# A change to a kernel

A Trainium2 kernel in raw Bass. Each change is traced through the code before it is run; then its result is given, and at the end why.

## The inputs

The reference program's inputs, by name, type and shape:

~~~text
x: float32 [4, 96, 56, 56]
L0_conv_w_qkv: float32 [144, 96]
L0_conv_w_proj: float32 [96, 48]
L0_conv_b_proj: float32 [96]
L1_conv_w_in: float32 [384, 96]
L1_conv_conv_w: float32 [192, 1, 3, 3]
L1_conv_conv_b: float32 [192]
L1_conv_x_proj_weight: float32 [8, 38, 192]
L1_conv_dt_projs_weight: float32 [8, 192, 6]
L1_conv_dt_projs_bias: float32 [8, 192]
L1_conv_A_logs: float32 [1536, 16]
L1_conv_Ds: float32 [1536]
L1_conv_ln_w: float32 [192]
L1_conv_ln_b: float32 [192]
L1_conv_w_out: float32 [96, 192]
L2_conv_w1: float32 [192, 96]
L2_conv_b1: float32 [192]
L2_conv_w2: float32 [96, 192]
L2_conv_b2: float32 [96]
L2_conv_ln_w: float32 [96]
L2_conv_ln_b: float32 [96]
L3_conv_in_proj_w: float32 [384, 96]
L3_conv_conv_w: float32 [192, 1, 3, 3]
L3_conv_conv_b: float32 [192]
L3_conv_x_proj_w: float32 [4, 38, 192]
L3_conv_dt_proj_w: float32 [4, 192, 6]
L3_conv_dt_proj_b: float32 [4, 192]
L3_conv_A_log: float32 [4, 192, 16]
L3_conv_Ds: float32 [4, 192]
L3_conv_ln_g: float32 [192]
L3_conv_ln_b: float32 [192]
L3_conv_c1_w: float32 [384, 192, 1, 1]
L3_conv_c1_b: float32 [384]
L3_conv_bn1_g: float32 [384]
L3_conv_bn1_b: float32 [384]
L3_conv_bn1_m: float32 [384]
L3_conv_bn1_v: float32 [384]
L3_conv_c2_w: float32 [384, 1, 3, 3]
L3_conv_c2_b: float32 [384]
L3_conv_bn2_g: float32 [384]
L3_conv_bn2_b: float32 [384]
L3_conv_bn2_m: float32 [384]
L3_conv_bn2_v: float32 [384]
L3_conv_c3_w: float32 [96, 384, 1, 1]
L3_conv_c3_b: float32 [96]
L3_conv_se1_w: float32 [48, 96]
L3_conv_se1_b: float32 [48]
L3_conv_se2_w: float32 [96, 48]
L3_conv_se2_b: float32 [96]
~~~

## The kernel

This version passes the check below. Parts that the changes do not touch are left out, as marked.

~~~python
from contextlib import ExitStack
import numpy as np
import concourse.bass as bass
from concourse import mybir
F32 = mybir.dt.float32
BF16 = mybir.dt.bfloat16
ALU = mybir.AluOpType
ACT = mybir.ActivationFunctionType
AX = mybir.AxisListType
H = W = 56
L = H * W
T = 448
NT = L // T
# ... lines 14 to 17 left out
        self.nc, self.D, self.names = nc, D, 0
        self.PS = ctx.enter_context(nc.psum_tensor("PS", [128, 8, 512], F32))
# ... lines 20 to 57 left out
def prologue(chip, ctx, D):
# ... lines 59 to 65 left out
    with ExitStack() as c2:
# ... lines 67 to 85 left out
        def none(e):
            pass
# ... lines 88 to 112 left out
def prep_at(n):
# ... lines 114 to 117 left out
    if at < 14:
        return ("sum", b + 1, at // 2) if at % 2 == 0 else None
# ... lines 120 to 128 left out
def ring_uses():
    n, freed = {}, {"act": 0, "dve": 0}
    def use(by, *key):
        n[key] = len(n), by, freed[by]
        freed[by] += 1
# ... lines 134 to 154 left out
def attention(chip, K, D, src, dst, scr):
    PS = chip.PS
# ... lines 157 to 159 left out
    with ExitStack() as ctx:
# ... lines 161 to 191 left out
        scaled, summed = sems("scaled"), sems("summed")
# ... lines 193 to 201 left out
        def pe(e):
# ... lines 203 to 220 left out
            def values(b, i):
                room("v", b, i)
                for j, t in enumerate(range(*V_PAIRS[i])):
# ... lines 224 to 253 left out
            def pv(m):
# ... lines 255 to 262 left out
                for i, t in enumerate(slot_tiles(pi)):
# ... lines 264 to 283 left out
            for n in range(NSTEP):
# ... lines 285 to 290 left out
                for i, t in enumerate(slot_tiles(at % 13)):
# ... lines 292 to 303 left out
                if item:
# ... lines 305 to 307 left out
                    elif what == "qk":
                        qk(b, i)
                    elif what == "v":
# ... lines 311 to 315 left out
                elif m >= 0 and m % 13 == 12:
# ... lines 317 to 320 left out
        def act(e):
# ... lines 322 to 339 left out
            def root(b):
                e.wait_ge(full, filled("root", b, 0))
                e.activation(r_, PS[0:C, bank("root", b, 0), 0:1], ACT.Sqrt,
# ... lines 343 to 365 left out
            def rows(j):
                q0 = KT[row_tiles(j)[0]][0]
                n = sum(KT[t][1] for t in row_tiles(j))
# ... lines 369 to 398 left out
            for n in range(NSTEP):
# ... lines 400 to 411 left out
                if item:
                    what, b, i = item
                    if what == "sum":
                        add_up(b, i)
                    elif what == "mean":
                        mean(b)
                    elif what == "square":
                        square(b, i)
                    elif what == "root":
                        root(b)
                    elif what == "qk":
                        high(b, i)
                    elif what == "v":
# ... lines 425 to 432 left out
        def dve(e):
# ... lines 434 to 439 left out
            def negative(j, k):
# ... lines 441 to 451 left out
                elif k == 2:
                    e.scalar_tensor_tensor(out=mr2[:, c], in0=mr[:, c], scalar=-1.0, in1=nm[:, c, 0], op0=ALU.mult,
                                           op1=ALU.subtract).then_inc(neg, 1)
                elif k == 3:
# ... lines 456 to 502 left out
        def pool(e):
# ... lines 504 to 512 left out
            def finish(g, qc):
# ... lines 514 to 518 left out
                e.tensor_tensor(o, o, rb[:, cols], ALU.mult).then_inc(scaled, 1)
                if h == 0 and qc == 0:
                    e.wait_ge(x_ld[b % 2], 16 * (b // 2 + 1))
                e.wait_ge(scaled, NT * g + qc + 1)
# ... lines 523 to 541 left out
        def sp(e):
# ... lines 543 to 550 left out
            def stack(g):
# ... lines 552 to 557 left out
                for j, (a, c) in enumerate([(0, 0), (0, 1), (1, 0), (1, 1), (0, 2), (2, 0)]):
# ... lines 559 to 561 left out
            def denominators(g):
# ... lines 563 to 572 left out
                if g:
                    e.wait_ge(scaled, NT * g)
# ... lines 575 to 624 left out
def mirrored(off, dims, ro, rd):
    back = lambda o, ds: o + sum((k - 1) * s for s, k in ds)
# ... lines 627 to 635 left out
def taps(e, acc, pad, cw, c, t, done, group):
    o = rows8(acc)
# ... lines 638 to 646 left out
class SplitTaps:
# ... lines 648 to 660 left out
    def pool(self, e, g, acc):
        for j in range(1, 9):
# ... lines 663 to 666 left out
            e.tensor_tensor(acc, self.tmp[:, (n - 1) % self.RING, :] if j == 1 else acc, self.tmp[:, n % self.RING, :],
# ... lines 668 to 674 left out
def front(chip, K, D, lay, pair, src, xc, zd, yacc, S):
    PS, pre, w = chip.PS, lay.pre, lay.width
    groups = {who: [(c, t) for c in range(3) for t in range(NT) if FRONT_TAPS[c][t] == who] for who in "DGP"}
    tiles = [("x", t, c) for c in range(3) for t in range(NT)]
    for n, (t, c) in enumerate((t, c) for t in range(NT) for c in range(3, 6)):
# ... lines 680 to 682 left out
    with ExitStack() as ctx:
# ... lines 684 to 707 left out
        def pe(e):
# ... lines 709 to 719 left out
            for n, (kind, t, c) in enumerate(tiles):
# ... lines 721 to 735 left out
        def act(e):
            def drain(n):
# ... lines 738 to 741 left out
                elif kind == "x":
# ... lines 743 to 751 left out
            def finish(who, g):
                c, t = groups[who][g]
                if who == "D":
# ... lines 755 to 760 left out
            for i in range(2):
# ... lines 762 to 765 left out
                e.activation(r, PS[0:C, 6 + i, 0:1], ACT.Sqrt, bias=K["eps5"][0:C, :]).then_inc(gn_act, 1)
# ... lines 767 to 770 left out
            for m in range(9 * len(groups["G"])):
                g, j = divmod(m, 9)
                c, t = groups["G"][g]
# ... lines 774 to 782 left out
                for who, k in where.get(m, []):
                    finish(who, k)
            for who, k in where.get("last", []):
                finish(who, k)
        def dve(e):
# ... lines 788 to 811 left out
            for g, (c, t) in enumerate(groups["D"]):
# ... lines 813 to 816 left out
        def pool(e):
# ... lines 818 to 823 left out
            for g in range(len(groups["G"])):
                if g >= 2:
                    e.wait_ge(ready, finished_after(groups, "G", g - 2))
                split.pool(e, g, pacc[:, g % 2, :])
            if lay.dup:
                e.wait_ge(ready, len(groups["D"]) + len(groups["G"]))
# ... lines 830 to 832 left out
        def sp(e):
# ... lines 834 to 841 left out
            for n, (kind, t, c) in enumerate(tiles):
# ... lines 843 to 850 left out
def finishes(groups):
    out, last = {}, 9 * len(groups["G"]) - 1
    for who, late in (("D", 6), ("G", 4)):
        for g in range(len(groups[who])):
            m = (last + 1) * (g + 1) // len(groups[who]) + late
            out.setdefault(m if m <= last else "last", []).append((who, g))
    return out
def finished_after(groups, who, g):
    where, n = finishes(groups), 0
    for m in list(range(9 * len(groups["G"]))) + ["last"]:
        for k in where.get(m, []):
            n += 1
            if k == (who, g):
                return n
NHC, NTR, NH = 3, 3, 3
def scans(chip, K, D, lay, pair, xc, yacc, bcd, S):
    PS, pre, w = chip.PS, lay.pre, lay.width
# ... lines 868 to 887 left out
    def use(q, what, c=0):
# ... lines 889 to 893 left out
    with ExitStack() as ctx:
# ... lines 895 to 945 left out
        def pe(e):
# ... lines 947 to 987 left out
            def prepare(q, r):
# ... lines 989 to 991 left out
                elif r in (first + 1, first + 2):
                    pre_delta(q, r - first - 1)
                elif r == 6 and not ratio:
                    pre_delta(q, 2)
                elif r == 9 and not ratio:
                    total(q, 0)
            def prepare_late(q, r):
                if ratio and r == 7:
                    pre_delta(q, 2)
                elif ratio and 10 <= r < 13:
                    total(q, r - 10)
                elif not ratio and r in (10, 12):
                    total(q, r // 2 - 4)
            def gather_n(g):
                q, nn = divmod(g, 16)
                for c in range(3):
# ... lines 1008 to 1011 left out
                    elif c == on_dve(g):
# ... lines 1013 to 1015 left out
            def seed(q, c):
# ... lines 1017 to 1019 left out
                for i, p in enumerate(pieces(order, jj, w)):
# ... lines 1021 to 1039 left out
        def act(e):
# ... lines 1041 to 1114 left out
            def weight(u):
# ... lines 1116 to 1120 left out
                elif u >= NW:
# ... lines 1122 to 1187 left out
        def dve(e):
# ... lines 1189 to 1206 left out
            def prepare(q, s):
                if ratio and s == 30:
                    one_less(q)
                elif s in AFTER:
# ... lines 1211 to 1234 left out
            def scan(g, c):
# ... lines 1236 to 1243 left out
                elif g == 0 and c < 2:
# ... lines 1245 to 1252 left out
                elif c >= on_dve(g) and g >= NH:
# ... lines 1254 to 1322 left out
        def pool(e):
# ... lines 1324 to 1336 left out
            def prepare(q, r):
                if ratio and 1 <= r < 4:
                    gather(q, r - 1)
                elif ratio and 11 <= r < 14:
                    inputs(q, r - 11)
            def input1(g):
# ... lines 1343 to 1347 left out
                elif g >= NTR:
# ... lines 1349 to 1386 left out
                e.dma_start(dw[:, s], D[pre + "dw"][k]).then_inc(xp_ld[s], 16)
            def put_rows(q):
                if q >= 2:
                    e.wait_ge(t_done, 16 * (q - 1))
                e.wait_ge(x_free, use(q, "proj") + 1)
                for i in range(2):
                    e.dma_start(bcd[q % 2, :, i, :], rows[32 * i:32 * i + 32, :]).then_inc(rows_out, 16)
            def spread(g):
                q, nn = divmod(g, 16)
                if nn == 0:
                    e.wait_ge(rows_out, 32 * (q + 1))
                if g >= NBS:
                    e.wait_ge(t_done, g - NBS + 1)
                    e.wait_ge(h_done, products_before(g - NBS + 1))
                    e.wait_ge(hp_done, g - NBS + 1)
                for m in range(2):
                    e.dma_start(BC[64 * m:64 * m + 64, g % NBS],
                                bcd[q % 2, 16 * m + nn:16 * m + nn + 1].broadcast_to([64, 2, T])).then_inc(bc_ld[g % NBS], 16)
            put_rows(0)
            for g in range(min(NBS - 1, NG)):
                spread(g)
            for g in range(NG):
                q, r = divmod(g, 16)
                if q % NT == 0 and r == 0 and q // NT + 1 < NK:
                    load(q // NT + 1)
                if q + 1 < NQS and r == 4:
                    put_rows(q + 1)
                if g + NBS - 1 < NG:
                    spread(g + NBS - 1)
        chip.stage(pe, act, dve, pool, sp)
        sems.zero()
class NormGate:
    def __init__(self, chip, sb, sems, K, yacc, w, zd, pair, lg, lb):
        self.PS, self.K, self.yacc, self.w = chip.PS, K, yacc, w
        self.src, self.lg, self.lb = zd[pair], lg, lb
        self.ysum, self.sqsum = sb("ysum", [128, 2, T]), sb("sqsum", [128, 2, T])
        self.sq, self.z = sb("sq", [128, 2, 3, T]), sb("z", [128, 2, 3, T])
        self.sd, self.rs = sb("sd", [112, 2, 8]), sb("rs", [112, 2, 8])
        self.wide = sb("wide", [112, 2, 4, 128])
        self.z_ld = [sems("z_ld") for _ in range(2)]
        self.summed, self.mean_mm, self.centred = sems("summed"), sems("mean_mm"), sems("centred")
        self.squared, self.sq_summed, self.var_mm = sems("squared"), sems("sq_summed"), sems("var_mm")
        self.rooted, self.inverse, self.widened = sems("rooted"), sems("inverse"), sems("widened")
        self.spread_mm, self.scaled, self.shifted, self.gated = (sems(n) for n in ("spread_mm", "scaled", "shifted", "gated"))
    def y(self, c, t):
        return view(self.yacc, c * H * self.w + 8 * t * self.w, [[self.w, 8], [1, 56]])
    def dve_sum(self, e, t):
        s = rows8(self.ysum[:, t % 2, :])
        if t >= 2:
            e.wait_ge(self.mean_mm, t - 1)
        e.tensor_tensor(s, self.y(0, t), self.y(1, t), ALU.add).then_inc(self.summed, 1)
        e.wait_ge(self.summed, 2 * t + 1)
        e.tensor_tensor(s, s, self.y(2, t), ALU.add).then_inc(self.summed, 1)
    def pe_mean(self, e, t):
        e.wait_ge(self.summed, 2 * t + 2)
        if t:
            e.wait_ge(self.centred, t)
        e.matmul(self.PS[:, 5, 0:T], self.K["blk"][:], self.ysum[:, t % 2, :], start=True, stop=True).then_inc(self.mean_mm, 1)
    def dve_centre(self, e, t):
        e.wait_ge(self.mean_mm, t + 1)
        for c in range(3):
            a = e.tensor_tensor(self.y(c, t), self.y(c, t), rows8(self.PS[:, 5, 0:T]), ALU.subtract)
        a.then_inc(self.centred, 1)
    def act_square(self, e, t):
        e.wait_ge(self.centred, t + 1)
        if t >= 2:
            e.wait_ge(self.sq_summed, 2 * (t - 1))
        for c in range(3):
            a = e.activation(rows8(self.sq[:, t % 2, c, :]), self.y(c, t), ACT.Square)
        a.then_inc(self.squared, 1)
    def pool_sum(self, e, t):
        s = self.sqsum[:, t % 2, :]
        e.wait_ge(self.squared, t + 1)
        if t >= 2:
            e.wait_ge(self.var_mm, t - 1)
        e.tensor_tensor(s, self.sq[:, t % 2, 0, :], self.sq[:, t % 2, 1, :], ALU.add).then_inc(self.sq_summed, 1)
        e.wait_ge(self.sq_summed, 2 * t + 1)
        e.tensor_tensor(s, s, self.sq[:, t % 2, 2, :], ALU.add).then_inc(self.sq_summed, 1)
    def pe_var(self, e, t):
        e.wait_ge(self.sq_summed, 2 * t + 2)
# ... lines 1467 to 1480 stand in the diff
        if t >= 2:
            e.wait_ge(self.widened, t - 1)
        e.reciprocal(self.rs[:, t % 2, :], self.sd[:, t % 2, :]).then_inc(self.inverse, 1)
    def act_widen(self, e, t):
        e.wait_ge(self.inverse, t + 1)
        if t >= 2:
            e.wait_ge(self.spread_mm, t - 1)
        e.activation(self.wide[:, t % 2].rearrange("p q (i c) -> p (q i) c", i=2),
                     self.rs[:, t % 2, :].unsqueeze(2).broadcast_to([112, 8, 64]), ACT.Copy).then_inc(self.widened, 1)
    def pe_spread(self, e, t):
        e.wait_ge(self.widened, t + 1)
        if t:
            e.wait_ge(self.scaled, t)
        for q in range(4):
            a = e.matmul(self.PS[:, 7, 112 * q:112 * q + 112], self.wide[:, t % 2, q, :], self.K["ident"][0:112, 0:112],
                         start=True, stop=True)
        a.then_inc(self.spread_mm, 1)
    def dve_scale(self, e, t):
        e.wait_ge(self.spread_mm, t + 1)
        e.wait_ge(self.centred, t + 1)
        for c in range(3):
            y = self.y(c, t)
            a = e.scalar_tensor_tensor(out=y, in0=y, scalar=self.lg[:, c:c + 1], in1=rows8(self.PS[:, 7, 0:T]),
                                       op0=ALU.mult, op1=ALU.mult)
        a.then_inc(self.scaled, 1)
    def act_shift(self, e, t):
        e.wait_ge(self.scaled, t + 1)
        for c in range(3):
            a = e.activation(self.y(c, t), self.y(c, t), ACT.Identity, bias=self.lb[:, c:c + 1])
        a.then_inc(self.shifted, 1)
    def pool_gate(self, e, t):
        e.wait_ge(self.shifted, t + 1)
        e.wait_ge(self.z_ld[t % 2], 16 * (t // 2 + 1))
        for c in range(3):
            a = e.tensor_tensor(self.y(c, t), self.y(c, t), rows8(self.z[:, t % 2, c, :]), ALU.mult)
        a.then_inc(self.gated, 1)
    def load(self, e, t):
        if t >= 2:
            e.wait_ge(self.gated, t - 1)
        e.dma_start(self.z[:, t % 2], self.src[:, :, t * T:t * T + T]).then_inc(self.z_ld[t % 2], 16)
def halves(e, wide, src, done):
    for i in range(2):
        e.dma_start(wide[64 * i:64 * i + 64, i], src[64 * i:64 * i + 64]).then_inc(done, 16)
def tail1(chip, K, D, pair, src, dst, yacc, zd):
    PS, w = chip.PS, L1.width
    with ExitStack() as ctx:
        sb = lambda n, s, d=F32: chip.sb(ctx, n, s, d)
        wo, lg, lb = sb("wo", [128, 2, 3, C]), sb("lg", [128, 3]), sb("lb", [128, 3])
        xr, yo = sb("xr", [C, 4, T]), sb("yo", [C, 4, T])
        sems = Sems(chip, ctx)
        wo_zero, w_ld, l_ld = sems("wo_zero"), sems("w_ld"), sems("l_ld")
        norm = NormGate(chip, sb, sems, K, yacc, w, zd, pair, lg, lb)
        out_mm, added = sems("out_mm"), sems("added")
        x_ld, y_out = ([sems(s) for _ in range(4)] for s in ("x_ld", "y_out"))
        def pe(e):
            def out(t, i):
                u = 2 * t + i
                if u == 0:
                    e.wait_ge(w_ld, 32)
                e.wait_ge(norm.gated, t + 1)
                if u >= 4:
                    e.wait_ge(added, u - 3)
                for c in range(3):
                    a = e.matmul(PS[0:C, u % 4, 0:T], wo[:, i, c, :], norm.y(c, t), start=(c == 0), stop=(c == 2))
                a.then_inc(out_mm, 1)
            for r in range(-1, NT + 3):
                if r + 1 < NT:
                    norm.pe_mean(e, r + 1)
                if 0 <= r < NT:
                    norm.pe_var(e, r)
                if r >= 3:
                    out(r - 3, 0)
                if 0 <= r - 1 < NT:
                    norm.pe_spread(e, r - 1)
                if r >= 3:
                    out(r - 3, 1)
        def act(e):
            for r in range(-1, NT + 2):
                if 0 <= r - 1 < NT:
                    norm.act_root(e, r - 1)
                if r == 2:
                    e.wait_ge(l_ld, 32)
                if r >= 2:
                    norm.act_shift(e, r - 2)
                if 0 <= r - 1 < NT:
                    norm.act_widen(e, r - 1)
                if r + 1 < NT:
                    norm.act_square(e, r + 1)
        def dve(e):
            def add(t, i):
                u = 2 * t + i
                s = u % 4
                e.wait_ge(out_mm, u + 1)
                e.wait_ge(x_ld[s], 16 * (u // 4 + 1))
                if u >= 4:
                    e.wait_ge(y_out[s], 16 * (u // 4))
                e.tensor_tensor(yo[:, s, :], PS[0:C, s, 0:T], xr[:, s, :], ALU.add).then_inc(added, 1)
            norm.dve_sum(e, 0)
            e.memset(wo[:], 0.0).then_inc(wo_zero, 1)
            for r in range(-1, NT + 3):
                if r + 2 < NT:
                    norm.dve_sum(e, r + 2)
                if 0 <= r - 1 < NT:
                    norm.dve_inverse(e, r - 1)
                if r + 1 < NT:
                    norm.dve_centre(e, r + 1)
                if r == 1:
                    e.wait_ge(l_ld, 32)
                if r >= 4:
                    add(r - 4, 1)
                if 0 <= r - 1 < NT:
                    norm.dve_scale(e, r - 1)
                if r >= 3:
                    add(r - 3, 0)
            add(NT - 1, 1)
        def pool(e):
            for r in range(-1, NT + 2):
                if r >= 2:
                    norm.pool_gate(e, r - 2)
                if r + 1 < NT:
                    norm.pool_sum(e, r + 1)
        def sp(e):
            def load(u):
                t, i = divmod(u, 2)
                if u >= 4:
                    e.wait_ge(added, u - 3)
                e.dma_start(xr[:, u % 4, :], src[2 * pair + i][:, t * T:t * T + T]).then_inc(x_ld[u % 4], 16)
            def store(u):
                t, i = divmod(u, 2)
                e.wait_ge(added, u + 1)
                e.dma_start(dst[2 * pair + i][:, t * T:t * T + T], yo[:, u % 4, :]).then_inc(y_out[u % 4], 16)
            e.dma_start(lg[:], D["l1lg"]).then_inc(l_ld, 16)
            e.dma_start(lb[:], D["l1lb"]).then_inc(l_ld, 16)
            for t in range(2):
                norm.load(e, t)
            e.wait_ge(wo_zero, 1)
            halves(e, wo, D["l1wo"], w_ld)
            for u in range(4):
                load(u)
            for t in range(NT):
                if t + 2 < NT:
                    norm.load(e, t + 2)
                for u in (2 * t, 2 * t + 1):
                    store(u)
                    if u + 4 < 2 * NT:
                        load(u + 4)
            for s in range(4):
                e.wait_ge(y_out[s], 16 * len(range(s, 2 * NT, 4)))
        chip.stage(pe, act, dve, pool, sp)
        sems.zero()
class Fold:
    def __init__(self, sb, sems, name, K, bias):
        self.K, self.bias = K, bias
        self.t, self.o = sb(name, [128, 4, 3]), sb(name + "o", [128, 2, 3])
        self.root, self.step = sems("root"), sems("step")
    def act(self, e):
        e.activation(self.o[:, 0], self.t[:, 3], ACT.Sqrt, bias=self.K["eps5"][:]).then_inc(self.root, 1)
    def dve(self, e):
        t, o = self.t, self.o
        e.wait_ge(self.root, 1)
        e.reciprocal(o[:, 1], o[:, 0]).then_inc(self.step, 1)
        e.wait_ge(self.step, 1)
        e.tensor_tensor(o[:, 0], o[:, 1], t[:, 0], ALU.mult).then_inc(self.step, 1)
        e.wait_ge(self.step, 2)
        e.tensor_tensor(o[:, 1], self.bias, t[:, 2], ALU.subtract).then_inc(self.step, 1)
        e.wait_ge(self.step, 3)
# ... lines 1647 to 1658 stand in the diff
    with ExitStack() as ctx:
        sb = lambda n, s, d=F32: chip.sb(ctx, n, s, d)
        lg, lb = sb("lg", [128, 3]), sb("lb", [128, 3])
        b1, b2 = sb("b1", [128, 3]), sb("b2", [128, 3])
        w1, cw, w3 = sb("w1", [128, 2, 3, 384]), sb("cw", [128, 3, 9]), sb("w3", [128, 3, C])
        diag = sb("diag", [128, 9, 128])
        c3b, s1w, s1b = sb("c3b", [C, 1]), sb("s1w", [C, 48]), sb("s1b", [48, 1])
        s2w, s2b = sb("s2w", [48, C]), sb("s2b", [C, 1])
        pad = sb("pad", [128, 3, 58, 58])
        cv = sb("cv", [128, 2, 3, T])
        acc = sb("acc", [128, 2, 3, T])
        t3, xr = sb("t3", [C, 2, L]), sb("xr", [C, L])
        sums, sm, s1, s2 = sb("sums", [C, 2, NT]), sb("sm", [C, 1]), sb("s1", [48, 1]), sb("s2", [C, 1])
        sems = Sems(chip, ctx)
        folds = [Fold(sb, sems, f"bn{i + 1}", K, b[:]) for i, b in enumerate((b1, b2))]
        bn1, bn2 = (f.o for f in folds)
        norm = NormGate(chip, sb, sems, K, yacc, w, zd, pair, lg, lb)
        split = SplitTaps(sb, sems, pad, cw)
        l_ld, w1_zero, w1_ld, w_ld, x_ld = sems("l_ld"), sems("w1_zero"), sems("w1_ld"), sems("w_ld"), sems("x_ld")
        pad_zero, diag_ready = sems("pad_zero"), sems("diag_ready")
        full, drained, tapped = sems("full"), sems("drained"), sems("tapped")
        relued, red_mm, reduced = sems("relued"), sems("red_mm"), sems("reduced")
        freed = sems("freed")
        pooled, se_dve, y_ready, y_out = (sems(s) for s in ("pooled", "se_dve", "y_ready", "y_out"))
        place = {}
        for r in range(NK + 10):
            for what in [(r - 3, c) for c in range(3)] + [(r - 5, "tap")]:
                if 0 <= what[0] < NK and (what[1] != "tap" or TAIL_TAPS[what[0]][2] == "P"):
                    place[what] = len(place)
            for i in range(2):
                if r == NT * (i + 1) + 8:
# ... lines 1690 to 1699 stand in the diff
                u = place[k, c]
                if k == 0 and c == 0:
                    e.wait_ge(w1_ld, 32)
                e.wait_ge(norm.gated, t + 1)
                if u >= 4:
                    e.wait_ge(drained, u - 3)
                for cc in range(3):
                    a = e.matmul(PS[:, u % 4, 0:T], w1[:, i, cc, 128 * c:128 * c + 128], norm.y(cc, t),
                                 start=(cc == 0), stop=(cc == 2))
                a.then_inc(full, 1)
            def tap(k):
                t = k % NT
                u = place[k, "tap"]
                e.wait_ge(diag_ready, 1)
                e.wait_ge(drained, max(u - 3, place[k + 1 if t + 1 < NT else k, 2] + 1))
                for j in range(9):
                    dy, dx = j // 3, j % 3
                    a = e.matmul(PS[:, u % 4, 0:T], diag[:, j, :], pad[:, 2, 8 * t + dy:8 * t + dy + 8, dx:dx + 56],
                                 start=(j == 0), stop=(j == 8))
                a.then_inc(full, 1)
            def reduce_(k):
                e.wait_ge(relued, k + 1)
                if k:
                    e.wait_ge(reduced, k)
                for c in range(3):
                    a = e.matmul(PS[0:C, 4, 0:T], w3[:, c, :], cv[:, k % 2, c, :], start=(c == 0), stop=(c == 2))
                a.then_inc(red_mm, 1)
            def squeeze(i):
                u = place["squeeze", i]
                e.wait_ge(pooled, i + 1)
                e.wait_ge(drained, u - 3)
                e.matmul(PS[0:48, u % 4, 0:1], s1w[:], sm[:], start=True, stop=True).then_inc(full, 1)
            def excite(i):
                u = place["excite", i]
                e.wait_ge(drained, u)
                e.matmul(PS[0:C, u % 4, 0:1], s2w[:], s1[:], start=True, stop=True).then_inc(full, 1)
            for r in range(-1, NK + 10):
                if r + 1 < NT:
                    norm.pe_mean(e, r + 1)
                if 0 <= r < NT:
                    norm.pe_var(e, r)
                if r == 2:
                    e.wait_ge(w_ld, 112)
                if 0 <= r - 3 < NK:
                    expand(r - 3, 0)
                if 0 <= r - 1 < NT:
                    norm.pe_spread(e, r - 1)
                if 0 <= r - 3 < NK:
                    expand(r - 3, 1)
                    expand(r - 3, 2)
                if 0 <= r - 5 < NK and TAIL_TAPS[r - 5][2] == "P":
                    tap(r - 5)
                if ("squeeze", r // NT - 2) in place and r % NT == 1:
                    squeeze(r // NT - 2)
                elif ("excite", r // NT - 2) in place and r % NT == 2:
                    excite(r // NT - 2)
                if 0 <= r - 6 < NK:
                    reduce_(r - 6)
        def act(e):
            def drain(k, c):
                t = k % NT
                u = place[k, c]
                if u == 0:
                    e.wait_ge(pad_zero, 1)
                    e.wait_ge(folds[0].step, 5)
                if k >= NT:
                    e.wait_ge(tapped, 9 * tap_groups("D", min(k - NT + 1, NT - 1)))
                    e.wait_ge(relued, min(k - NT + 2, NT))
                e.wait_ge(full, u + 1)
                e.activation(pad[:, c, 1 + 8 * t:9 + 8 * t, 1:57], rows8(PS[:, u % 4, 0:T]), ACT.Relu,
                             scale=bn1[:, 0, c:c + 1], bias=bn1[:, 1, c:c + 1]).then_inc(drained, 1)
            def product(k, c, j):
                if j == 0:
                    t = k % NT
                    e.wait_ge(drained, place[k + 1 if t + 1 < NT else k, c] + 1)
                split.act(e, c, k % NT, tap_group("G", k, c), j)
            def relu(k, c):
                v = k % 2
                if k >= 2:
                    e.wait_ge(red_mm, k - 1)
                who, x = TAIL_TAPS[k][c], total_at(k, c)
                if who == "P":
                    u = place[k, "tap"]
                    e.wait_ge(full, u + 1)
                    x = PS[:, u % 4, 0:T]
                elif who == "D":
                    e.wait_ge(tapped, 9 * (tap_group("D", k, c) + 1))
                else:
                    e.wait_ge(split.used, split.done(tap_group("G", k, c)))
                a = e.activation(cv[:, v, c, :], x, ACT.Relu, scale=bn2[:, 0, c:c + 1],
# ... lines 1790 to 1796 stand in the diff
                i, t = divmod(k, NT)
                e.wait_ge(red_mm, k + 1)
                e.activation(t3[:, i, t * T:t * T + T], PS[0:C, 4, 0:T], ACT.Identity, bias=c3b[:],
                             accum_out=sums[:, i, t:t + 1]).then_inc(reduced, 1)
            def squeeze(i):
                u = place["squeeze", i]
                e.wait_ge(full, u + 1)
                e.activation(s1[:], PS[0:48, u % 4, 0:1], ACT.Relu, bias=s1b[:], scale=1.0 / L).then_inc(drained, 1)
            def excite(i):
                u = place["excite", i]
                e.wait_ge(full, u + 1)
                if i:
                    e.wait_ge(y_ready, 2 * i)
                e.activation(s2[:], PS[0:C, u % 4, 0:1], ACT.Sigmoid, bias=s2b[:]).then_inc(drained, 1)
            for r in range(-1, NK + 11):
                if 0 <= r - 1 < NT:
                    norm.act_root(e, r - 1)
                if 0 <= r - 2 < NT:
                    norm.act_shift(e, r - 2)
                if 0 <= r - 1 < NT:
                    norm.act_widen(e, r - 1)
                if r + 1 < NT:
                    norm.act_square(e, r + 1)
                if r == -1:
                    e.wait_ge(l_ld, 96)
                    for f in folds:
                        f.act(e)
                if r == 2:
                    e.wait_ge(w_ld, 112)
                if r == 6:
                    e.wait_ge(folds[1].step, 5)
                if 0 <= r - 7 < NK:
                    keep(r - 7)
                mine = TAIL_TAPS[r - 5].find("G") if 0 <= r - 5 < NK else -1
                for n in range(3):
                    if 0 <= r - 6 < NK:
                        a = relu(r - 6, sorted(range(3), key=lambda c: "PDG".index(TAIL_TAPS[r - 6][c]))[n])
                        if n == 2:
                            a.then_inc(relued, 1)
                    if n == 0 and ("squeeze", r // NT - 2) in place and r % NT == 2:
                        squeeze(r // NT - 2)
                    elif n == 0 and ("excite", r // NT - 2) in place and r % NT == 3:
                        excite(r // NT - 2)
                    for j in range(3):
                        if mine >= 0:
                            product(r - 5, mine, 3 * n + j)
                        if j == 1 and 0 <= r - 3 < NK:
                            drain(r - 3, n)
        def dve(e):
            def tap(k, c):
# ... lines 1847 to 1856 stand in the diff
                e.reduce_sum(sm[:], sums[:, i, :], axis=AX.X).then_inc(pooled, 1)
            def final(i):
                e.wait_ge(drained, place["excite", i] + 1)
                e.tensor_scalar(s2[:], s2[:], 1.0, None, ALU.add).then_inc(se_dve, 1)
                e.wait_ge(se_dve, i + 1)
                e.wait_ge(x_ld, 16 * (i + 1))
                for h in range(2):
                    cols = slice(h * L // 2, h * L // 2 + L // 2)
                    e.scalar_tensor_tensor(out=xr[:, cols], in0=t3[:, i, cols], scalar=s2[:], in1=xr[:, cols],
                                           op0=ALU.mult, op1=ALU.add).then_inc(y_ready, 1)
            norm.dve_sum(e, 0)
            e.memset(w1[:], 0.0).then_inc(w1_zero, 1)
            for r in range(-1, NK + 5):
                if r + 2 < NT:
                    norm.dve_sum(e, r + 2)
                if 0 <= r - 1 < NT:
                    norm.dve_inverse(e, r - 1)
                if r + 1 < NT:
                    norm.dve_centre(e, r + 1)
                if r == 0:
                    e.wait_ge(l_ld, 96)
                    for f in folds:
                        f.dve(e)
                if r == 2:
                    e.wait_ge(w_ld, 112)
                if r == NT + 7:
                    total(0)
                mine = [c for c in range(3) if TAIL_TAPS[r - 5][c] == "D"] if 0 <= r - 5 < NK else []
                for c in mine[:1]:
                    tap(r - 5, c)
                if 0 <= r - 1 < NT:
                    norm.dve_scale(e, r - 1)
                for c in mine[1:]:
                    tap(r - 5, c)
                if r == NT + 10:
                    final(0)
            total(1)
            final(1)
        def pool(e):
            for r in range(-1, NK + 5):
                if 0 <= r - 2 < NT:
                    norm.pool_gate(e, r - 2)
                if r + 1 < NT:
                    norm.pool_sum(e, r + 1)
                if r == 0:
                    edges(e, pad, pad_zero)
                    e.wait_ge(w_ld, 112)
                    for k in range(9):
                        a = e.tensor_scalar(diag[:, k, :], K["ident"][:], cw[:, 2, k:k + 1], None, ALU.mult)
                    a.then_inc(diag_ready, 1)
                k = r - 5
                if 0 <= k < NK and "G" in TAIL_TAPS[k]:
                    c = TAIL_TAPS[k].index("G")
                    if k >= 2:
                        e.wait_ge(relued, k - 1)
                    split.pool(e, tap_group("G", k, c), acc[:, k % 2, c, :])
        def sp(e):
            for t, k in ((lg, "l3lg"), (lb, "l3lb"), (b1, "c1b"), (b2, "c2b"), (folds[0].t, "bn1"), (folds[1].t, "bn2")):
                e.dma_start(t[:], D[k]).then_inc(l_ld, 16)
            for t in range(2):
                norm.load(e, t)
            for t, k in ((cw, "c2w"), (w3, "c3w"), (c3b, "c3b"), (s1w, "s1w"), (s1b, "s1b"), (s2w, "s2w"), (s2b, "s2b")):
                e.dma_start(t[:], D[k]).then_inc(w_ld, 16)
            e.wait_ge(w1_zero, 1)
            halves(e, w1, D["c1w"], w1_ld)
            for t in range(2, NT):
                norm.load(e, t)
            for i in range(2):
                if i:
                    e.wait_ge(y_out, 32 * i)
                e.dma_start(xr[:], src[2 * pair + i]).then_inc(x_ld, 16)
                for h in range(2):
                    cols = slice(h * L // 2, h * L // 2 + L // 2)
                    e.wait_ge(y_ready, 2 * i + h + 1)
                    e.dma_start(dst[2 * pair + i][:, cols], xr[:, cols]).then_inc(y_out, 16)
            e.wait_ge(y_out, 64)
        chip.stage(pe, act, dve, pool, sp)
        sems.zero()
def ssm(chip, K, D, lay, src, dst, zd, bcd):
    w = lay.width
# ... lines 1937 to 1980 left out
def local(chip, K, D, src, dst, scr):
    PS = chip.PS
# ... lines 1983 to 1991 left out
    with ExitStack() as ctx:
# ... lines 1993 to 2003 left out
        S, R, E = sb("S", [112, 2, 616]), sb("R", [112, 2, 616]), sb("E", [112, 2, 616])
# ... lines 2005 to 2022 left out
        summed, divided, scaled, chosen = sems("summed"), sems("divided"), sems("scaled"), sems("chosen")
# ... lines 2024 to 2043 left out
        def pe(e):
            def before(b, what):
# ... lines 2046 to 2057 left out
                elif name == "var":
                    e.wait_ge(gn_act, b + 1)
                    e.matmul(PS[0:C, P, 0:1], K["gn"][:], v_, start=True, stop=True).then_inc(full(name), 1)
                elif name == "centre":
# ... lines 2062 to 2064 left out
                elif name == "stat":
# ... lines 2066 to 2093 left out
            def turn(n):
                b, i, j = tile(n)
                e.wait_ge(scaled, n + 1)
# ... lines 2097 to 2100 left out
                for h, blocks in enumerate(key_blocks(i, j)):
                    for k, (_, off, kn) in enumerate(blocks):
# ... lines 2103 to 2105 left out
            def gather(n):
# ... lines 2107 to 2113 left out
                blocks = [(k, q, kn) for k, (q, _, kn) in enumerate(first)] + \
                         [(4 + k, q, kn) for k, (q, _, kn) in enumerate(rest)]
                for u, (k, q, kn) in enumerate(blocks):
# ... lines 2117 to 2119 left out
            def hidden(g, h):
# ... lines 2121 to 2125 left out
                elif g:
# ... lines 2127 to 2163 left out
        def act(e):
            def before(b, what):
# ... lines 2166 to 2175 left out
                if name == "var":
                    e.activation(r_, PS[0:C, P, 0:1], ACT.Sqrt, bias=K["eps5"][0:C, :]).then_inc(free(name), 1)
                elif name == "centre":
# ... lines 2179 to 2184 left out
                elif name == "stat":
# ... lines 2186 to 2190 left out
                    else:
                        e.activation(rows[:, c % 2, :], PS[0:2, P, 0:T], ACT.Sqrt, bias=clamp[:, 0:1]).then_inc(free(name), 1)
# ... lines 2193 to 2199 left out
            def roots(b):
                e.wait_ge(st_ld, 32 * b)
                e.activation(st[:, 0, :], st[:, 0, :], ACT.Sqrt, bias=K["eps5"][0:112, :]).then_inc(rooted, 1)
                e.activation(st[:, 1, :], st[:, 1, :], ACT.Sqrt).then_inc(rooted, 1)
# ... lines 2204 to 2215 left out
            def keep(n):
# ... lines 2217 to 2222 left out
                for h, blocks in enumerate((first, rest)):
# ... lines 2224 to 2257 left out
        def dve(e):
# ... lines 2259 to 2306 left out
            def divide(n):
                s = n % 2
                e.wait_ge(summed, n + 1)
                if n >= 2:
                    e.wait_ge(scaled, n - 1)
# ... lines 2312 to 2318 left out
            def scale(n):
# ... lines 2320 to 2322 left out
                e.tensor_scalar(E[:, s, 0:nk], E[:, s, 0:nk], den[:, s, 1:2], None, ALU.mult).then_inc(scaled, 1)
# ... lines 2324 to 2507 left out
def program(nc, D, x, out, stages=(0, 1, 2, 3)):
    with ExitStack() as ctx:
# ... lines 2510 to 2513 left out
        zd = nc.dram_tensor("zscratch", (2, 128, 3, L), F32, kind="Internal").ap()
# ... lines 2515 to 2518 left out
        for i, s in enumerate(stages):
# ... lines 2520 to 2522 left out
            elif s == 1:
                ssm(chip, K, D, L1, a, b, zd, bcd)
            elif s == 2:
# ... lines 2526 to 2611 left out
    D = {n: nc.dram_tensor(f"in_{n}", a.shape, F32, kind="ExternalInput").ap() for n, a in arrays.items()}
# ... lines 2613 to 2622 left out
~~~

## The check

Each version is built for the chip and then run in the instruction-level simulator with its race detector on. The run must end, and the outputs must be finite and agree with the reference within bounds. A version can fail by a data race, a semaphore race, a deadlock, NaN or inf, wrong values, a read of memory that it has not written, or a refusal by the build. The simulator fills memory that was never written with NaN and refuses most reads of bytes that still belong to an earlier tile. The race detector takes semaphore waits and drains, with what follows from them, as order. Queue order serves between TensorE's matmuls and transposes, except in the row-tile case below; on another engine it does not order a compute instruction's write after an earlier compute instruction's read, whatever the distance. It also counts as data races, when nothing orders them, two engines on one PSUM bank and 32-partition quadrant, reads included; two matmuls from different row tiles of one tiling mode into one bank and quadrant; and two Pool instructions in which different Q7 cores both read or both write the same 16 partitions, the cores being counted from each operand's start partition. A wait on an engine's compute instruction covers its earlier compute instructions. Most reads of SBUF or PSUM bytes last written under another tensor's name are refused, padding included.

## Change 1, to the kernel above

~~~diff
--- before.py
+++ after.py
@@ -1467,14 +1467,14 @@
         if t:
             e.wait_ge(self.rooted, t)
         for q in range(4):
-            a = e.matmul(self.PS[0:112, 6, 2 * q:2 * q + 2], self.sqsum[:, t % 2, 112 * q:112 * q + 112],
+            a = e.matmul(self.PS[0:112, 7, T + 2 * q:T + 2 * q + 2], self.sqsum[:, t % 2, 112 * q:112 * q + 112],
                          self.K["blk"][:, 0:128:64], start=True, stop=True)
         a.then_inc(self.var_mm, 1)
     def act_root(self, e, t):
         e.wait_ge(self.var_mm, t + 1)
         if t >= 2:
             e.wait_ge(self.inverse, t - 1)
-        e.activation(self.sd[:, t % 2, :], self.PS[0:112, 6, 0:8], ACT.Sqrt,
+        e.activation(self.sd[:, t % 2, :], self.PS[0:112, 7, T:T + 8], ACT.Sqrt,
                      bias=self.K["eps5"][0:112, :]).then_inc(self.rooted, 1)
     def dve_inverse(self, e, t):
         e.wait_ge(self.rooted, t + 1)
@@ -1647,12 +1647,17 @@
         e.tensor_tensor(o[:, 1], o[:, 1], o[:, 0], ALU.mult).then_inc(self.step, 1)
         e.wait_ge(self.step, 4)
         e.tensor_tensor(o[:, 1], o[:, 1], t[:, 1], ALU.add).then_inc(self.step, 1)
-FREE = 4
+IN_SBUF = 2
 TAIL_TAPS = ("DDP", "DDG", "DDP", "DDG", "DDG", "DGP", "DDG", "DDG", "DGP", "DDG", "DDG", "DDG", "DDG", "DGP")
 def tap_group(who, k, c):
     return sum(t.count(who) for t in TAIL_TAPS[:k]) + TAIL_TAPS[k][:c].count(who)
 def tap_groups(who, k):
     return sum(t.count(who) for t in TAIL_TAPS[:k + 1])
+D_GROUPS = [(k, c) for k, t in enumerate(TAIL_TAPS) for c in range(3) if t[c] == "D"]
+def relued_last(k, c):
+    return "G" not in TAIL_TAPS[k] and c == TAIL_TAPS[k].rfind("D")
+def freed_after(d):
+    return sum(not relued_last(k, c) for k, c in D_GROUPS[:d + 1])
 def tail3(chip, K, D, pair, src, dst, yacc, zd):
     PS, w = chip.PS, L3.width
     NK = 2 * NT
@@ -1690,10 +1695,9 @@
                     place["squeeze", i] = len(place)
                 elif r == NT * (i + 1) + 9:
                     place["excite", i] = len(place)
-        NSB = tap_groups("D", FREE - 1)
         def total_at(k, c):
             d = tap_group("D", k, c)
-            return PS[:, 5 + (d - NSB) % 3, 0:T] if TAIL_TAPS[k][c] == "D" and k >= FREE else acc[:, k % 2, c, :]
+            return PS[:, 5 + d % 3, 0:T] if TAIL_TAPS[k][c] == "D" and d != IN_SBUF else acc[:, k % 2, c, :]
         def pe(e):
             def expand(k, c):
                 i, t = divmod(k, NT)
@@ -1790,7 +1794,7 @@
                                  bias=bn2[:, 1, c:c + 1])
                 if who == "P":
                     a.then_inc(drained, 1)
-                elif who == "D" and k >= FREE:
+                elif who == "D" and not relued_last(k, c):
                     a.then_inc(freed, 1)
                 return a
             def keep(k):
@@ -1847,10 +1851,10 @@
                 t = k % NT
                 e.wait_ge(drained, place[k + 1 if t + 1 < NT else k, c] + 1)
                 d = tap_group("D", k, c)
-                if k < FREE and k >= 2:
-                    e.wait_ge(relued, k - 1)
-                elif d >= NSB + 3:
-                    e.wait_ge(freed, d - NSB - 2)
+                if d >= 3 and relued_last(*D_GROUPS[d - 3]):
+                    e.wait_ge(relued, D_GROUPS[d - 3][0] + 1)
+                elif d >= 3:
+                    e.wait_ge(freed, freed_after(d - 3))
                 taps(e, total_at(k, c), pad, cw, c, t, tapped, d)
             def total(i):
                 e.wait_ge(reduced, NT * (i + 1))
~~~

### Trace

1. The diff, hunk by hunk.
 - `pe_var`: its output moves from bank 6, columns 0-7, to bank 7, columns `T`..`T + 7` (448-455), partitions 0-111.
 - `act_root`: its PSUM input moves to the same place.
 - Constants: `FREE` goes; `IN_SBUF`, `D_GROUPS`, `relued_last` and `freed_after` arrive.
 - `total_at`: D totals go to bank `5 + d % 3`, except d = 2, which stays in `acc`.
 - `relu`: `freed` is incremented for every D group that is not the last relu of its row.
 - `dve` `tap`: waits on `relued` or `freed` for the group three earlier.
 `NormGate` is shared by `tail1` and `tail3`.

2. Operands and shapes. Column 455 lies inside the 512 fp32 columns of the bank, and each matmul writes two fp32 columns, so nothing crosses a bank. `act_root` reads exactly the eight columns that `for q in range(4)` writes. Operand legality closes.

3. Accumulation bits. The Trainium skill's PSUM page says a `first_mm` matmul clears the bits of its whole bank in the quadrants written, not the data. Both `pe_var` and `pe_spread` use `start=True, stop=True`, so no group stays open across another and the data stay. No wrong sums arise from sharing bank 7.

4. Who else uses bank 7? `pe_spread` writes `self.PS[:, 7, 112 * q:112 * q + 112]`, and `dve_scale` reads `rows8(self.PS[:, 7, 0:T])`. Bank 6 previously kept var and root apart from these two. In `NormGate` the bank now has four users on three engines: PE (var, spread), ACT (root) and DVE (scale). The columns are disjoint, but the PSUM page says different addresses in one bank and quadrant still collide, and the check counts such pairs, reads included. So each cross-engine pair needs a semaphore path.

5. Pair root(t) against spread(t-1), in `tail1`.
 - PE at r = 1: `pe_mean(2)`, `pe_var(1)`, no `out`, then `pe_spread(0)`.
 - `pe_var(1)` increments `var_mm` to 2.
 - `pe_spread(0)` waits `e.wait_ge(self.widened, t + 1)`, that is 1. With t = 0 there is no `scaled` wait.
 - ACT at r = 1: `act_root(0)`, `act_widen(0)` (making `widened` 1), `act_square(2)`.
 - ACT at r = 2: `act_root(1)`, which waits `var_mm` 2. Its `inverse` wait applies only from t = 2.
 Is spread(0) before root(1)? `var_mm` 2 comes from var(1), which precedes spread(0) on PE, so that wait does not cover spread(0). Is root(1) before spread(0)? `widened` 1 comes from widen(0), which precedes root(1) on ACT. Neither direction is ordered. PE writes bank 7, partitions 0-127, while ACT may read bank 7, partitions 0-111.

6. Could another chain order that pair? `act_root(1)` follows `act_square(2)`, which waits `centred` 3. That is `dve_centre(2)`, in DVE iteration r = 1. There DVE runs `dve_sum(3)`, `dve_inverse(0)`, `dve_centre(2)`, and only afterwards `dve_scale(0)`, the instruction that waits `spread_mm` 1. So centre(2) does not depend on spread(0). `dve_inverse(0)` needs only `rooted` 1, and `dve_sum(3)` waits `mean_mm` 2, from `pe_mean(1)` at PE r = 0. No path exists through DVE. `act_shift`, which waits `scaled`, starts at ACT r = 2, after that iteration's root. The pair stays open.

7. Pair var(t) against scale(t-2): does PE at r = 2 write before DVE has finished scale(0)? `pe_var(2)` waits `sq_summed` 6 and `rooted` 2.
 - `sq_summed` 6 comes from `pool_sum(2)`, which needs `squared` 3 (square(2), hence centre(2)) and `var_mm` 1. Pool's first `pool_gate` is at r = 2 and precedes only `pool_sum(3)`.
 - `rooted` 2 comes from root(1), which step 6 traced without meeting `scaled`.
 - The earlier `pe_mean(3)` waits `summed` 8 and `centred` 3, both from DVE r = 1 ahead of scale(0).
 So the PE write of var(2) is unordered against the DVE read of scale(0), on quadrants 0-3 of bank 7.

8. Pair root(1) against scale(0): ACT and DVE both read bank 7. Root(1) has no wait on `scaled`, and scale(0) waits `spread_mm` 1 and `centred` 1 only. Unordered as well.

9. A middle trip, t = 4. Root(4) in ACT r = 5 follows shift(2) in ACT r = 4, which covers scale(2). It waits `var_mm` 5 and `inverse` 3. Spread(3) on PE waits `widened` 4 (ACT r = 4) and `scaled` 3, and comes after var(4). Again nothing joins root(4) and spread(3). On the last trip, root(6) waits `var_mm` 7 while spread(5) follows var(6) on PE: the same gap. The fault recurs from t = 1 on, in `tail1` and in `tail3`, whose PE loop also puts `pe_var(r)` before `pe_spread(r - 1)`.

10. The new `tail3` placement. `TAIL_TAPS` rows 0-2 give D groups (0,0), (0,1), (1,0), (1,1), (2,0), (2,1).
 - d = 0 takes bank 5 at DVE r = 5, after `dve_centre(6)` in the same iteration, whose matmul mean(6) was the last. Free.
 - d = 1 takes bank 6, which no norm step uses now.
 - d = 2 stays in `acc[:, 1, 0, :]`, since bank 7 is still busy at r = 6.
 - d = 5 takes bank 7 at r = 7, behind `dve_scale(6)` because it sits in `mine[1:]`. Scale(6) needs spread(6), which needs widen(6), after root(6). Ordered.

11. The `freed` counts. In a row "DDP", relu order is P, c = 0, c = 1, so c = 1 carries `relued` and `relued_last(0, 1)` is true: no second increment lands on it. d = 3 waits `freed` 1 from (0,0); d = 4 waits `relued` 1; d = 5 waits `freed` 2 from (0,0) and (1,0). In "DGP" rows G comes last, so D increments `freed`. The counts agree with the relu order.

12. Deadlock through the earlier waits? d = 3 at DVE r = 6 needs relu(0,0) at ACT r = 6. That follows widen(5), which needs inverse(5), issued earlier in DVE r = 6, and shift(4), which needs scale(4) from DVE r = 5. d = 4 at r = 7 needs `relued` 1 from ACT r = 6. No cycle shows.

13. Weighing. The tap reshuffle of `tail3` holds. The shared bank does not: ACT's root(t) and PE's spread(t-1), PE's var(t) and DVE's scale(t-2), and root(t) against scale(t-1) all meet in bank 7 with no wait joining them. The missing order is a property of the code on every schedule, and `tail1` meets it first, at root(1) against spread(0). The forecast is a data race reported as a PSUM bank conflict.

Verdict before the run: it fails with a data race (chance of passing: 4 in 100).

### Result

The version failed with a data race.

~~~text
PsumBankConflict: PSUM bank conflict (core 0): Activation READ(PS) and the earlier PE WRITE(PS) both use PSUM bank 7, partitions 0-31, and nothing orders them: the earlier instruction is PE instruction #10969 and engine Activation is only synchronized with PE instructions through #10965.
Prior Instruction I-80237 :  PE Matmult out=[dt.float32@PS_set+3920:[[4096, 128], [1, 112]]] in=[dt.float32@ident_1_set:[[128, 112], [1, 112]], dt.float32@wide_183_set+384:[[1024, 112], [1, 128]]] start_tensor_calc=True stop_tensor_calc=True tile_size=(128, 128) tile_position=(0, 0)  update:S[spread_mm_195]++1
Current Instruction I-80403 : ACT Activation wait:S[var_mm_191]>=2 out=[dt.float32@sd_181_set+8:[[16, 112], [1, 8]]] in=[dt.float32@PS_set+4032:[[4096, 112], [1, 8]], dt.float32@eps5_10_set:[[1, 112], [1, 1]], 1, 0] func=ActivationFunctionType.Sqrt  update:S[rooted_192]++1
~~~

## Trying a fix

Step 5 found it: PE #10969 is spread(0), Activation is root(1), whose `var_mm` wait of 2 covers PE only through #10965. Var needs a bank without spread or totals: bank 4, guarded against `reduce_(0)`. Early totals also overwrite banks 5 and 7 after unwaited DVE reads.

~~~diff
--- before.py
+++ after.py
@@ -1468,5 +1468,5 @@
             e.wait_ge(self.rooted, t)
         for q in range(4):
-            a = e.matmul(self.PS[0:112, 7, T + 2 * q:T + 2 * q + 2], self.sqsum[:, t % 2, 112 * q:112 * q + 112],
+            a = e.matmul(self.PS[0:112, 4, 2 * q:2 * q + 2], self.sqsum[:, t % 2, 112 * q:112 * q + 112],
                          self.K["blk"][:, 0:128:64], start=True, stop=True)
         a.then_inc(self.var_mm, 1)
@@ -1475,5 +1475,5 @@
         if t >= 2:
             e.wait_ge(self.inverse, t - 1)
-        e.activation(self.sd[:, t % 2, :], self.PS[0:112, 7, T:T + 8], ACT.Sqrt,
+        e.activation(self.sd[:, t % 2, :], self.PS[0:112, 4, 0:8], ACT.Sqrt,
                      bias=self.K["eps5"][0:112, :]).then_inc(self.rooted, 1)
     def dve_inverse(self, e, t):
@@ -1724,4 +1724,6 @@
             def reduce_(k):
                 e.wait_ge(relued, k + 1)
+                if k == 0:
+                    e.wait_ge(norm.rooted, NT)
                 if k:
                     e.wait_ge(reduced, k)
@@ -1856,4 +1858,8 @@
                 elif d >= 3:
                     e.wait_ge(freed, freed_after(d - 3))
+                if d == 0:
+                    e.wait_ge(norm.centred, NT)
+                elif d == IN_SBUF + 3:
+                    e.wait_ge(norm.scaled, NT)
                 taps(e, total_at(k, c), pad, cw, c, t, tapped, d)
             def total(i):
~~~

Bank 4 is idle in `tail1`; in `tail3` its next user is `reduce_(0)`, now behind root(6). Root(6) needs nothing issued after `reduce_(0)` on PE, so no cycle appears. Waits on `centred` 7 and `scaled` 7 order d = 0 and d = 5 behind the DVE reads in centre(6) and scale(6), both issued earlier. Left-out lines of `taps` and the stage boundaries remain the risk; a pass is likely. Chance of passing: 88 in 100.

The patched version passed the check.

The run confirms bank 4 with the `rooted` wait in `reduce_(0)`; no chip was tried. The patch cures the fault and keeps the new totals and `IN_SBUF = 2`. It gives up any overlap of `reduce_(0)` with root(6) in `tail3`. That `centred` and `scaled` are needed before d = 0 and d = 5 follows from the printed reads, with `taps` left out; no run tested those waits alone. The printed code shows no further place to mend.

## Why change 1 failed

The deciding rule is in the check's text and the Trainium skill's PSUM page: accesses of two engines conflict by bank and 32-partition quadrant, not by address, so free columns give no separation. Before the change var and root had bank 6 to themselves while the norm steps ran, and there `var_mm` and `rooted` alternate them. A chip would be harmed whenever the accesses overlap: the page reports `PSUM_COLLISION`, status 1004, and wrong data for colliding reads.

The trace in hindsight. The forecast was right, and step 5 decided it. The pairs of steps 7 to 9 were not reported. Step 9's last sentence is too wide for `tail3`: from r = 3 on, ACT issues `drain(r - 3, 2)` before `act_root(r)`, and that drain waits `full` from `expand(r - 3, 2)`, which PE issues after `pe_spread(r - 1)`. So in `tail3` root(t) against spread(t-1) is open only at t = 1 and t = 2.

Step 10 is false at "Free." and "Ordered.": both rest on DVE queue order, which the check says does not order a write after an earlier read. `dve_centre(6)` reads bank 5 before d = 0 writes it, and `dve_scale(6)` reads bank 7 before d = 5 writes it. The printed `drained`, `relued` and `freed` waits do not cover those reads; the body of `taps` is left out. So step 13's "The tap reshuffle of `tail3` holds" is false too, and likely hides a second race, which no run showed. The patched version orders both with waits on `norm.centred` and `norm.scaled`.

To carry over. When a PSUM result is moved into free columns of a bank that others use, find a semaphore path for every cross-engine pair in that bank and quadrant. When an engine other than TensorE writes over bytes that it read earlier, look for a wait or a drain, since the check does not take queue order there.
